# A change to a kernel

A Trainium2 kernel in raw Bass. Each change is traced through the code before it is run; then its result is given, and at the end why.

## The inputs

From the reference program:

~~~python
kernel_name = 'mk_seq_postln_d1_jaxref_r4_5dff55'
~~~

The reference program's inputs, by name, type and shape:

~~~text
L0_attn_x: float32 [4, 1024, 256]
L0_attn_in_proj_w: float32 [768, 256]
L0_attn_in_proj_b: float32 [768]
L0_attn_out_proj_w: float32 [256, 256]
L0_attn_out_proj_b: float32 [256]
L0_ffn_router_weight: float32 [16, 256]
L0_ffn_e_bias: float32 [16]
L0_ffn_gate_w: float32 [16, 128, 256]
L0_ffn_up_w: float32 [16, 128, 256]
L0_ffn_down_w: float32 [16, 256, 128]
L0_ffn_sh_gate_w: float32 [256, 256]
L0_ffn_sh_up_w: float32 [256, 256]
L0_ffn_sh_down_w: float32 [256, 256]
~~~

## The kernel

This version passes the check below. Parts that the changes do not touch are left out, as marked.

~~~python
import concourse.bass as bass
from concourse import mybir
from contextlib import ExitStack
F32 = mybir.dt.float32
F16 = mybir.dt.float16
ALU = mybir.AluOpType
ACT = mybir.ActivationFunctionType
AX = mybir.AxisListType
P = 128
B, S, D = 4, 1024, 256
T = B * S
H, HD = 16, 16
WIN = 64
NE, I, NSH, TOPK = 16, 128, 2, 4
NX = NE + NSH
EPS = 1e-5
CH = 512
NC = T // CH
NT = CH // P
KD = D // P
NH2 = S // CH
WSC = 64.0
BIG = 32768.0
NCB, NHB = 4, 3
HG = 4
NG = H // HG
NR = B * NG
VW = HG * (HD + 1)
MR = 112
SLOTS = [(qc, kt, max(qc * CH, kt * P - WIN)) for qc in range(NH2) for kt in range(S // P)
         if kt * P - WIN < (qc + 1) * CH]
NSL = len(SLOTS)
def max_units():
    units = []
    for t in range(S // P):
        w = min(P * t + P + WIN, S)
        for piece, (lo, hi) in enumerate([(0, min(w, CH)), (CH, w)]):
            if hi > lo:
                n = {1: 1, 2: 2, 3: 2}.get(CH // (hi - lo), HG)
                units += [(t, piece, lo, hi, range(h, h + n)) for h in range(0, HG, n)]
# ... lines 41 to 43 left out
NEEDS = [0, next(u for u, (t, _, _, hi, _) in enumerate(UNITS) if t * P >= CH or hi > CH)]
SECOND = next(u for u, (t, *_) in enumerate(UNITS) if t * P >= CH)
TAIL = 5
def share(slot):
    cols = [(qc + 1) * CH - q0 for qc, _, q0 in SLOTS]
    lo, hi = (NU * sum(cols[:n]) // sum(cols) for n in (slot, slot + 1))
    return [((n - TAIL) % NU, n >= TAIL) for n in range(lo, hi)]
def settle(eng, sem):
    eng.sem_inc(sem, 1)
def wait(eng, sem, value):
    if not (isinstance(value, int) and value <= 0):
        eng.wait_ge(sem, value)
def rounds(eng, n, body):
    body(0, 0, 0)
    body(1, 1, 0)
    with eng.Fori(1, n // 2 - 1) as i:
        body(i * 2, 0, i)
        body(i * 2 + 1, 1, i)
    body(n - 2, 0, n // 2 - 1)
    body(n - 1, 1, n // 2 - 1, last=True)
def attention_moe(nc, x, xT, winT, bqkT, bvr, woutT, bout, rwT, ebias, gwT, uwT, dwT, sgT, suT, sdT, out):
    with ExitStack() as ctx:
        q_dram = nc.dram_tensor("q_dram", [2, B * D // 2, NH2, 2, CH], F16).ap()
        k_dram = nc.dram_tensor("k_dram", [2, B * D // 2, NH2, 2, CH], F16).ap()
        c_dram = nc.dram_tensor("c_dram", [NE, T], F32).ap()
        banks = [ctx.enter_context(nc.psum_tensor(f"bank{i}", [P, CH], F32)) for i in range(8)]
# ... lines 70 to 72 left out
            def sb(name, shape, dt):
                return where.enter_context(nc.sbuf_tensor(prefix + name, shape, dt))
# ... lines 75 to 78 left out
        o_all = keep("o_all", [P, NH2, NR, NT, HG * HD], F32)
        wh = {"g": keep("gh", [P, KD, NX, I], F16), "u": keep("uh", [P, KD, NX, I], F16), "d": keep("dh", [P, NX, D], F16)}
        wl = {"g": keep("gl", [P, KD, NX, I], F16), "u": keep("ul", [P, KD, NX, I], F16), "d": keep("dl", [P, NX, D], F16)}
        norms = norm_memory(keep)
        with ExitStack() as st:
            att = attention_memory(opener(st, "a_"))
        exps = expert_memory(keep)
        program(nc, ctx, banks, ident, proj, att, norms, exps, o_all, wh, wl, q_dram, k_dram, c_dram, x, xT, winT,
                bqkT, bvr, woutT, bout, rwT, ebias, gwT, uwT, dwT, sgT, suT, sdT, out)
def projection_memory(sb):
    stage = sb("stage", [P, KD, 3 * D], F32)
    winh = sb("winh", [P, KD, 3 * D], F16)
    winl = sb("winl", [P, KD, 3 * D], F16)
    bqk = sb("bqk", [P, 4], F32)
    bqs = sb("bqs", [P, 4], F32)
    bv = sb("bv", [P, NG, HG * HD], F32)
    xf = [sb(f"xf{p}", [P, KD, CH], F32) for p in range(2)]
    xh = [sb(f"xh{p}", [P, KD, CH], F16) for p in range(2)]
    xl = [sb(f"xl{p}", [P, KD, CH], F16) for p in range(2)]
    qkf = [sb(f"qkf{m}", [P, CH], F32) for m in range(4)]
    qk16 = [sb(f"qk16{p}", [P, 2, 4, CH], F16) for p in range(2)]
    return xf, xh, xl, qkf, qk16, stage, winh, winl, bqk, bqs, bv
def norm_memory(sb):
    wo = sb("wo", [P, KD, D], F32)
    rwf = sb("rwf", [P, KD, NE], F32)
    rwh = sb("rwh", [P, KD, NE], F16)
    rwl = sb("rwl", [P, KD, NE], F16)
    bo = sb("bo", [P, D], F32)
    eb = sb("eb", [P, NE], F32)
# ... lines 108 to 120 left out
    gt = sb("gt", [P, NT, NE, NE], F16)
    eq = sb("eq", [P, NT, NE, NE], F16)
    lower = sb("lower", [P, NE, NE], F16)
    rank = sb("rank", [P, NT, NE], F32)
    tot = sb("tot", [P, NT], F32)
    cw = sb("cw", [P, NT, NE], F32)
    cT = sb("cT", [NE, CH], F32)
    return wo, rwf, rwh, rwl, bo, eb, On, OnT, xb, x1c, z1, st, mv, ve, rstd, mhalf, th, sc, vm, pr, rk, gt, eq, lower, rank, tot, cw, cT
def attention_memory(sb):
    v_all = sb("v_all", [P, NR, S // P, VW], F32)
    QS = [sb(f"QS{p}", [P, NH2, HG, CH], F16) for p in range(2)]
    KS = [sb(f"KS{p}", [P, NH2, HG // 2, CH], F16) for p in range(2)]
# ... lines 133 to 146 stand in the diff
    cb = [sb(f"cb{i}", [P, CH], F32) for i in range(NCB)]
    sg = [sb(f"sg{i}", [P, CH], F32) for i in range(2)]
    hf = [sb(f"hf{i}", [P, CH], F32) for i in range(2)]
    hh = [sb(f"hh{i}", [P, CH], F16) for i in range(NHB)]
    hl = [sb(f"hl{i}", [P, CH], F16) for i in range(NHB)]
    z2 = sb("z2", [P, NT, D], F32)
    oo = sb("oo", [P, NT, D], F32)
    return x1h, x1l, cb, sg, hf, hh, hl, z2, oo
def program(nc, ctx, banks, ident, proj, att, norms, exps, o_all, wh, wl, q_dram, k_dram, c_dram, x, xT, winT,
            bqkT, bvr, woutT, bout, rwT, ebias, gwT, uwT, dwT, sgT, suT, sdT, out):
# ... lines 157 to 163 stand in the diff
    pre = sems("""w_loaded b_loaded w_hi w_lo bias_done ident_zero ident_done ones_done x_loaded0 x_loaded1 x_hi
        x_split proj_ready qk_f32 qk_hi qk_lo v_done qk_written0 qk_written1 """, "p_")
# ... lines 166 to 172 stand in the diff
        c_done cT_ready cT_done cT_written g_ready u_ready silu_done sc_done h_done hi_done lo_done down_done
        z2_done stats2_done var2_done eps2_done rstd2_done out_ready out_written """, "e_")
    c_loaded = list(sems(" ".join(f"c_loaded{i}" for i in range(NCB)), "e_").values())
    stacked = [[s[f"stacked{half}{p}"] for p in range(2)] for half in range(NH2)]
    negmax = [[s[f"negmax{half}{p}"] for p in range(2)] for half in range(NH2)]
    raw_loaded = [s["raw_loaded0"], s["raw_loaded1"]]
    NM = 6
    pbank = [banks[3 + m % 2] for m in range(4)] + banks[5:7]
    FIRST_S = [[range(*((NU - TAIL) * (n * NM + m + d) // (2 * NM) for d in range(2))) for m in range(NM)]
               for n in range(2)]
    sbank, stbank, otbank, aux = banks[0:3], banks[3:6], banks[6], banks[7]
    NRAW = 2 * KD + 1
# ... lines 185 to 190 stand in the diff
    def nbank(c):
        return banks[0:2] if isinstance(c, int) and c == 0 else banks[6:8]
    LAG = 2
    def kept(c):
        return o_all[:].rearrange("p h (b g) j n -> p (h b) g j n", g=NG)[:, bass.ds(c, 1)].squeeze(1)
    def tiles(a):
        return a[:].rearrange("p j (g n) -> p g j n", g=NG)
    STEPS0 = {2: ["on"], 3: ["ont"], 4: ["y"], 5: ["var"], 6: ["norm"], 7: ["x1t"], 8: ["logits"], 9: ["route0"],
              10: ["route1"], 11: ["route2", "route3"], 12: ["route4"]}
    STEPS = {0: "on", 1: "ont", 3: "y", 4: "var", 6: "norm", 7: "x1t", 9: "logits", 10: "route0", 11: "route1",
             12: "route2", 13: "route3", 14: "route4", 16: "cT"}
    def first_scores(c, m):
        return FIRST_S[c - NC + 2][m] if isinstance(c, int) and c >= NC - 2 else ()
# ... lines 204 to 209 left out
    with nc.Block() as block:
        @block.sync
        def _(sp):
# ... lines 213 to 216 left out
            for k in range(KD):
                sp.dma_start(stage[:, k, :], winT.rearrange("(k p) n -> p k n", p=P)[:, k]).then_inc(pre["w_loaded"], 16)
            sp.dma_start(bqk[:], bqkT).then_inc(pre["b_loaded"], 16)
            sp.dma_start(bv[:].rearrange("p g n -> p (g n)"), bvr.partition_broadcast(P)).then_inc(pre["b_loaded"], 16)
            load_x(1, 1)
            def project(c, p, k, last=False):
                sp.wait_ge(pre["qk_lo"], c * 4 + 4)
                settle(sp, s["settled"])
                for part in range(2):
                    for m in range(4):
                        dst = (q_dram, k_dram)[m // 2][part, bass.ds(k * (D // 2) + (m % 2) * HD * HG, HD * HG), p]
                        sp.dma_start(dst, qk16[p][:, part, m, :])\
                          .then_inc(qk_written[p], 16)
            def stack(G, p, half):
                for e in range(2):
                    for dst, src, n, both_at, one_at in ((QS[p], q_dram, HG // 2, 0, 2 * HD), (KS[p], k_dram, 0, HD, 0)):
                        a = src[:, bass.ds(G * (2 * HD) + e * HD, HD), half].rearrange("s d i t -> s d (i t)")
                        to = dst[:, half, n * e:n * e + 2, :].rearrange("p i t -> p (i t)")
                        at = 64 * e + both_at
                        sp.dma_start(to[at:at + 2 * HD], a).then_inc(stacked[half][p], 16)
                        at = 64 * e + one_at
                        sp.dma_start(to[at:at + HD], a[0]).then_inc(stacked[half][p], 16)
            def load_raw(n, p):
                wait(sp, s["w_lo"], (n - 1) * 3)
                g, u, d = parts(raw[p])
                if isinstance(n, int) and n < NSH:
# ... lines 243 to 245 left out
                    gs, us = (a[:, bass.ds(n - NSH, 1), :].squeeze(1).rearrange("(k p) i -> k p i", p=P)
                              for a in (gwT, uwT))
                    src = dwT[:, bass.ds(n - NSH, 1), :].squeeze(1)
                for kk in range(KD):
                    sp.dma_start(g[:, kk, :], gs[kk]).then_inc(raw_loaded[p], 16)
                    sp.dma_start(u[:, kk, :], us[kk]).then_inc(raw_loaded[p], 16)
                sp.dma_start(d, src).then_inc(raw_loaded[p], 16)
            def put_max(G, p, half):
                sp.wait_ge(s["mT_done"], G * NH2 + half + 1)
                sp.dma_start(QS[p][MR:MR + 1, half, :, :].rearrange("o h t -> o (h t)"), mT[half][:])\
# ... lines 256 to 261 stand in the diff
            stack(0, 0, 0)
            with sp.Fori(1, NC // 2 - 1) as i:
                project(i * 2, 0, i)
                project(i * 2 + 1, 1, i)
            stack(0, 0, 1)
# ... lines 267 to 277 stand in the diff
                put_max(G, p, 1)
                load_raw(G + NSH, p)
                if more:
                    sp.wait_ge(s["st_ready"], G * NST + FIRST * HG)
                    stack(G + 2, p, 0)
                if not last:
                    put_max(G + 1, 1 - p, 0)
# ... lines 285 to 294 stand in the diff
                sp.dma_start(xb[:], x[bass.ds(c * CH, CH), :].rearrange("(j p) n -> p j n", p=P))\
                  .then_inc(f["xb_loaded"], 16)
            def store_c(c):
                sp.wait_ge(f["cT_done"], c + 1)
                sp.dma_start(c_dram[:, bass.ds(c * CH, CH)], cT[:]).then_inc(f["cT_written"], 16)
            def load_c(t, e):
                if e == 0:
                    sp.wait_ge(f["cT_written"], t * 16 + 16)
                    settle(sp, s["settled"])
                wait(sp, f["sc_done"], t * NE + e - NCB + 1)
                sp.dma_start(cb[e % NCB][:], c_dram[e, bass.ds(t * CH, CH)].partition_broadcast(P))\
# ... lines 306 to 317 left out
            def load_xb2(t):
                if not (isinstance(t, int) and t >= NC - 2):
# ... lines 320 to 323 left out
            sp.wait_ge(s["pv_done"], NR * NSL)
            sp.wait_ge(s["o_done"], NR * NH2)
            sp.wait_ge(s["w_lo"], NX * 3)
            chunk(0, first=True)
            with sp.Fori(1, NC - 2) as t:
                chunk(t)
            chunk(NC - 2)
            chunk(NC - 1, last=True)
            sp.wait_ge(f["out_ready"], NC * NT)
            sp.dma_start(out[(NC - 1) * CH:, :].rearrange("(j p) n -> p j n", p=P), oo[:]).then_inc(f["out_written"], 16)
            sp.wait_ge(f["out_written"], 16 * NC)
        @block.gpsimd
# ... lines 336 to 349 stand in the diff
            pool.affine_select(out=ident[:], in_=ident[:], compare_op=ALU.not_equal, fill=1.0, base=0,
                               pattern=[[-1, P]], channel_multiplier=1).then_inc(pre["ident_done"], 1)
            for a in (QS[1], KS[1]):
                pool.memset(a[:], 0.0).then_inc(s["stack_zero"], 1)
            def split_x(c, p):
                pool.wait_ge(pre["x_hi"], c + 1)
                settle(pool, s["settled"])
                pool.tensor_tensor(xl[p][:], xf[p][:], xh[p][:], op=ALU.subtract).then_inc(pre["x_split"], 1)
            def project(c, p, k, last=False):
# ... lines 359 to 369 left out
                project(i * 2 + 1, 1, i)
            project(NC - 2, 0, NC // 2 - 1)
            project(NC - 1, 1, NC // 2 - 1, last=True)
            pool.memset(mhalf[:], -0.5).then_inc(f["consts"], 1)
            pool.memset(lower[:], 1.0).then_inc(f["consts"], 1)
            pool.wait_ge(f["consts"], 2)
            pool.affine_select(out=lower[:], in_=lower[:], compare_op=ALU.is_gt, fill=0.0, base=0,
                               pattern=[[1, NE], [-1, NE]], channel_multiplier=0).then_inc(f["consts"], 1)
            def copy_v(G, p):
# ... lines 379 to 389 stand in the diff
                for j in range(NT):
                    last_ = pool.tensor_tensor(xb[:, j, :], xb[:, j, :], bo[:], op=ALU.add)
                last_.then_inc(f["xb_done"], 1)
            def rstd_(w, c, var, eps, done):
                pool.wait_ge(var, c * NT + NT)
                settle(pool, s["settled"])
                pool.tensor_scalar(ve[w][:], mv[w][:, :, 1], EPS, None, op0=ALU.add).then_inc(eps, 1)
                pool.wait_ge(eps, c + 1)
                pool.tensor_tensor(rstd[w][:], ve[w][:], mhalf[:], op=ALU.pow).then_inc(done, 1)
            def first_norm(c):
                rstd_(0, c, f["var_done"], f["eps_done"], f["rstd_done"])
                pool.wait_ge(f["x1_done"], c * NT + NT)
                settle(pool, s["settled"])
# ... lines 403 to 410 stand in the diff
                add_bo(c)
                second_norm(c - 2)
                first_norm(c)
            second_norm(NC - 2)
            second_norm(NC - 1)
        @block.tensor
        def _(pe):
            def scores(G, p, k, u):
                t, piece, lo, hi, heads = UNITS[u]
                bank = sbank[u % 3]
                for half in range(NH2):
                    if u == NEEDS[half]:
                        pe.wait_ge(stacked[half][p], k * 128 + 128)
                wait(pe, s["max_done"], G * NU + u - 2)
                for n, h in enumerate(heads):
                    at = n * (hi - lo)
                    m0, m1 = max(lo, P * t + WIN), hi
                    mm = pe.matmul(bank[:, at:at + hi - lo], QS[p][0:MR, t // NT, h, t % NT * P:t % NT * P + P],
                                   KS[p][0:MR, piece, h % 2, 0:hi - lo], start=True, stop=(m1 <= m0))
                    if m1 > m0:
                        mm = pe.matmul(bank[:, at + m0 - lo:at + hi - lo], idb[:],
                                       tri[:, m0 - P * t - WIN:m1 - P * t - WIN], start=False, stop=True)
                mm.then_inc(s["s_ready"], 1)
            def scoresT(G, p, k, i, h):
                qc, kt, q0 = SLOTS[i]
                u = i * HG + h
# ... lines 437 to 461 stand in the diff
                pe.wait_ge(s["both_max"], G * NH2 + half + 1)
                if half:
                    pe.wait_ge(s["mT_done"], G * NH2 + 1)
                else:
                    wait(pe, s["o_done"], NH2 * G - 1)
                pe.transpose(aux[0:HG * NT, 0:P], mx[:, 0, half].rearrange("p h t -> p (h t)"), ident[:])\
                  .then_inc(s["mT_ready"], 1)
            def outT(G, qc):
                pe.wait_ge(s["ot_done"], G * NH2 + qc + 1)
                if qc and not (isinstance(G, int) and G == NR - 1):
                    pe.wait_ge(s["mT_done"], (G + 1) * NH2 + NH2)
                else:
                    wait(pe, s["o_done"], G * NH2 + qc)
                for j in range(NT):
                    mm = pe.transpose(aux[:, j * P:j * P + P], OTs[:, j * P:j * P + P], ident[:])
                mm.then_inc(s["ott_ready"], 1)
            def project(c, p, k, last=False):
                pe.wait_ge(pre["x_split"], c + 1)
                for m in range(NM):
                    bank = pbank[m]
# ... lines 482 to 485 left out
                    for half in range(1 if m < 4 else 2):
                        n = 0
                        for w, xx in ((winh, xh[p]), (winh, xl[p]), (winl, xh[p])):
                            for kk in range(KD):
                                if m < 4:
                                    mm = pe.matmul(bank[:], w[:, kk, m * P:m * P + P], xx[:, kk, :],
                                                   start=(n == 0), stop=(n == 5))
                                else:
                                    lo = (2 * (m - 4) + half) * P
                                    mm = pe.matmul(bank[:, half * D:half * D + D], xx[:, kk, lo:lo + P],
                                                   w[:, kk, 2 * D:3 * D], start=(n == 0), stop=(n == 5))
                                n += 1
# ... lines 498 to 505 stand in the diff
                project(i * 2, 0, i)
                project(i * 2 + 1, 1, i)
            project(NC - 2, 0, NC // 2 - 1)
# ... lines 509 to 515 stand in the diff
                    pe.wait_ge(f["on_copied"], c + 1)
                    if isinstance(c, int) and c == 0:
                        pe.wait_ge(s["max_done"], NR * NU)
                    for k in range(KD):
                        wait(pe, f["x1_lo"], c * KD)
                        wait(pe, f["cT_done"], c)
                        for j in range(NT):
                            mm = pe.transpose(nbank(c)[k][:, j * P:j * P + P], On[:, j, k * P:k * P + P], ident[:])
                        mm.then_inc(f["ont_ready"], 1)
                elif what == "y":
                    pe.wait_ge(f["ont_done"], c * KD + KD)
                    for j in range(NT):
                        for k in range(KD):
                            mm = pe.matmul(nbank(c)[j // 2][:, (j % 2) * D:(j % 2) * D + D], OnT[:, k, j * P:j * P + P],
                                           wo[:, k, :], start=(k == 0), stop=(k == KD - 1))
                    mm.then_inc(f["y_ready"], 1)
                elif what == "x1t":
                    pe.wait_ge(f["x1_done"], c * NT + NT)
                    for k in range(KD):
                        for j in range(NT):
                            mm = pe.transpose(nbank(c)[k][:, j * P:j * P + P], x1c[:, j, k * P:k * P + P], ident[:])
                        mm.then_inc(f["x1t_ready"], 1)
                elif what == "logits":
                    pe.wait_ge(f["x1_lo"], c * KD + KD)
                    for j in range(NT):
                        i = 0
                        for a, w in ((x1h, rwh), (x1l, rwh), (x1h, rwl)):
                            for k in range(KD):
                                mm = pe.matmul(nbank(c)[0][:, j * NE:j * NE + NE], a[:, k, bass.ds(c * CH + j * P, P)],
                                               w[:, k, :], start=(i == 0), stop=(i == 5))
                                i += 1
                    mm.then_inc(f["lg_ready"], 1)
                elif what == "cT":
                    pe.wait_ge(f["c_done"], c + 1)
                    for j in range(NT):
                        mm = pe.transpose(nbank(c)[0][0:NE, j * P:j * P + P], cw[:, j, :], ident[:])
                    mm.then_inc(f["cT_ready"], 1)
            pe.wait_ge(f["w_loaded"], 64)
            pe.wait_ge(f["rw_lo"], 1)
            def body(G, p, k, last=False):
                def some_scores(units):
                    for u, ahead in units:
                        if not ahead:
                            scores(G, p, k, u)
                        elif not last:
                            scores(G + 1, 1 - p, k + p, u)
                for i in range(NSL):
                    rest = share(i)
                    for h in range(HG):
                        scoresT(G, p, k, i, h)
                        some_scores(rest[h:h + 1])
                    some_scores(rest[HG:])
                    if i:
                        weighted(G, p, i - 1)
                    if i == MAXT[1]:
                        maxT(G, 1)
                    if i == OTT[1] and not (isinstance(G, int) and G == 0):
                        outT(G - 1, 1)
                    if i == OTT[0]:
                        outT(G, 0)
                    if i == MAXT[0] and not last:
                        maxT(G + 1, 0)
                    if last:
                        for what in STEPS0.get(i, ()):
                            step(0, what)
                weighted(G, p, NSL - 1)
            rounds(pe, NR, body)
            outT(NR - 1, 1)
            def up(t, n):
                N = t * NX + n
                for bank, w, free, ready in ((gbank[n % 2], "g", "silu_done", "g_ready"), (ubank[n % 2], "u", "h_done", "u_ready")):
                    wait(pe, f[free], N - 1)
                    i = 0
                    for ww, xx in ((wh[w], x1h), (wh[w], x1l), (wl[w], x1h)):
                        for k in range(KD):
                            mm = pe.matmul(bank[:], ww[:, k, n, :], xx[:, k, bass.ds(t * CH, CH)],
                                           start=(i == 0), stop=(i == 5))
                            i += 1
                    mm.then_inc(f[ready], 1)
            def down(t, n):
# ... lines 596 to 598 left out
                for j in range(NT):
                    y = ybank[j // 2][:, (j % 2) * D:(j % 2) * D + D]
                    for i, (a, w) in enumerate(((hh, wh["d"]), (hh, wl["d"]), (hl, wh["d"]))):
                        mm = pe.matmul(y, a[n % NHB][:, j * P:j * P + P], w[:, n, :],
                                       start=(n == 0 and i == 0 and j % 2 == 0),
                                       stop=(n == NX - 1 and i == 2), skip_group_check=True)
                mm.then_inc(f["down_done"], 1)
            step(0, "cT")
            pe.wait_ge(f["cT_done"], 1)
            pe.wait_ge(s["exp_done"], NR * NST)
            pe.wait_ge(s["max_done"], NR * NU)
            pe.wait_ge(s["o_done"], NR * NH2)
# ... lines 611 to 623 left out
            chunk(NC - 1, last=True)
            for n in range(NX - LAG, NX):
                down(NC - 1, n)
        @block.scalar
        def _(act):
            def load_x(c, p):
                act.wait_ge(pre["x_split"], c - 1)
                act.dma_start(xf[p][:], xT[:, bass.ds(c * CH, CH)].rearrange("(k p) t -> p k t", p=P))\
                   .then_inc(x_loaded[p], 16)
            def hi_x(c, p, k):
# ... lines 634 to 646 stand in the diff
                if not last:
                    hi_x(c + 1, 1 - p, k + p)
                for m in range(4):
                    act.wait_ge(pre["proj_ready"], c * NM + m + 1)
                    wait(act, pre["qk_lo"], c * 4 - 4 + m + 1)
# ... lines 652 to 657 stand in the diff
                project(i * 2, 0, i)
                project(i * 2 + 1, 1, i)
            project(NC - 2, 0, NC // 2 - 1)
            project(NC - 1, 1, NC // 2 - 1, last=True)
            def split_hi(n, p, k):
                act.wait_ge(raw_loaded[p], (k + 1) * 16 * NRAW)
                for src, dst in zip(parts(raw[p]), split_of(wh, n)):
                    act.mul(dst, src, WSC).then_inc(s["w_hi"], 1)
            def exp(G, p, i, h):
                qc, kt, q0 = SLOTS[i]
                u = i * HG + h
                act.wait_ge(s["st_ready"], G * NST + u + 1)
# ... lines 670 to 692 stand in the diff
                if what == "on":
                    wait(act, f["ont_ready"], c * KD)
                    for j in range(NT):
                        mm = act.copy(On[:, j, :].rearrange("p (g n) -> p g n", g=NG), kept(c)[:, :, j, :])
                    mm.then_inc(f["on_copied"], 1)
                elif what == "ont":
                    for k in range(KD):
                        act.wait_ge(f["ont_ready"], c * KD + k + 1)
                        wait(act, f["y_ready"], c)
                        act.copy(OnT[:, k, :], nbank(c)[k][:]).then_inc(f["ont_done"], 1)
                elif what == "x1t":
                    if isinstance(c, int) and c == 0:
                        act.wait_ge(s["v_copied"], NR)
# ... lines 706 to 717 left out
            def body(G, p, k, last=False):
                for i in range(NSL):
                    for h in range(HG):
                        exp(G, p, i, h)
                    if i == 0 and not (isinstance(G, int) and G == 0):
                        out_copy(G - 1, NH2 - 1)
                    if i == HALF[0] + 1:
                        out_copy(G, 0)
                    if i == HALF[0]:
                        split_hi(G + NSH, p, k + 1)
                    if i == MAXT[1]:
                        mT_copy(G, p, k, 1)
                    if i == MAXT[0] and not last:
                        mT_copy(G + 1, 1 - p, k + p, 0)
                    if last:
                        for what in STEPS0.get(i, ()):
                            step(0, what)
            rounds(act, NR, body)
            out_copy(NR - 1, NH2 - 1)
# ... lines 737 to 758 left out
        def _(dve):
            for a in (QS[0], KS[0]):
# ... lines 761 to 766 left out
            for a in KS:
                dve.memset(a[96:P], 1.0).then_inc(s["stack_const"], 2)
            def smax(G, p, u):
# ... lines 770 to 772 left out
                if u in (0, SECOND):
                    wait(dve, s["mT_ready"], G * NH2 - 1 + (u == SECOND))
                dve.tensor_reduce(mx[:, piece, t // NT, heads[0]:heads[0] + n, t % NT],
                                  sbank[u % 3][:, 0:n * w].rearrange("p (h k) -> p h k", h=n),
                                  AX.X, ALU.max).then_inc(s["max_done"], 1)
            def both(G, half):
                dve.wait_ge(s["max_done"], G * NU + (NU if half else SECOND))
                a, b = (mx[:, n, half, :, 0 if half else NT - 1:NT] for n in range(2))
                dve.tensor_tensor(a, a, b, op=ALU.max).then_inc(s["both_max"], 1)
            def normal(G, qc):
                n = G * NH2 + qc
                dve.wait_ge(s["ott_ready"], n + 1)
                o = aux[:].rearrange("p (j h e) -> p j h e", j=NT, e=32)
                dve.reciprocal(rec[:].unsqueeze(3), o[:, :, :, HD:HD + 1]).then_inc(s["rec_done"], 1)
                dve.wait_ge(s["rec_done"], n + 1)
                dst = o_all[:, qc, bass.ds(G, 1), :, :].squeeze(1)
                for j in range(NT):
                    mm = dve.tensor_tensor(dst[:, j, :].rearrange("p (h d) -> p h d", d=HD), o[:, j, :, 0:HD],
                                           rec[:, j, :].unsqueeze(2).to_broadcast([P, HG, HD]), op=ALU.mult)
                mm.then_inc(s["o_done"], 1)
            def split_lo(n, p):
                for i, (src, hi_, dst) in enumerate(zip(parts(raw[p]), split_of(wh, n), split_of(wl, n))):
                    dve.wait_ge(s["w_hi"], 3 * n + i + 1)
# ... lines 796 to 801 stand in the diff
                        if m == 0:
                            wait(dve, qk_written[p], k * 128)
                        dve.tensor_copy(qk16[p][:, 0, m, :], qkf[m][:]).then_inc(pre["qk_hi"], 1)
                    else:
                        dve.wait_ge(pre["proj_ready"], c * NM + m + 1)
                        for n in range(2):
                            dve.scalar_tensor_tensor(v_all[:, bass.ds(k * NG, NG), p * NT + 2 * (m - 4) + n, 0:HG * HD],
                                                     pbank[m][:, n * D:n * D + D].rearrange("p (g n) -> p g n", g=NG),
                                                     1.0 / WSC, bv[:], op0=ALU.mult, op1=ALU.add)\
                               .then_inc(pre["v_done"], 1)
                    for u in first_scores(c, m):
                        smax(0, 0, u)
            project(0, 0, 0)
            project(1, 1, 0)
            with dve.Fori(1, NC // 2 - 1) as i:
                project(i * 2, 0, i)
                project(i * 2 + 1, 1, i)
# ... lines 819 to 825 stand in the diff
            dve.scalar_tensor_tensor(rwl[:], rwf[:], WSC, rwh[:], op0=ALU.mult, op1=ALU.subtract)\
               .then_inc(f["rw_lo"], 1)
            dve.wait_ge(f["consts"], 3)
            def variance(w, c, z_done, per, stats_done, var_done):
                for j in range(NT):
                    dve.wait_ge(z_done, c * per + j // (NT // per) + 1)
                    dve.bn_stats(st[w][:, j, :], zz[w][:, j, :]).then_inc(stats_done, 1)
                for j in range(NT):
                    dve.wait_ge(stats_done, c * NT + j + 1)
                    settle(dve, s["settled"])
# ... lines 836 to 862 left out
            def route(c, part):
# ... lines 864 to 870 left out
                if part == 0:
                    dve.wait_ge(f["th_done"], c + 1)
                    link(dve.tensor_scalar(th[:], th[:], 0.5, 0.5, op0=ALU.mult, op1=ALU.add))
                    link(dve.tensor_tensor(sc[:], th[:], eb[:].unsqueeze(1).to_broadcast([P, NT, NE]), op=ALU.add))
# ... lines 875 to 914 left out
            def body(G, p, k, last=False):
                for i in range(NSL):
                    for u, ahead in share(i):
                        if not ahead:
                            smax(G, p, u)
                        elif not last:
                            smax(G + 1, 1 - p, u)
                    if i == MAXT[1]:
                        both(G, 1)
                    if i == OTT[1] and not (isinstance(G, int) and G == 0):
                        normal(G - 1, 1)
                    if i == OTT[0]:
                        normal(G, 0)
                    if i == MAXT[0] - 1 and not last:
                        both(G + 1, 0)
                    if i == HALF[0] + 1:
                        split_lo(G + NSH, p)
                    if last:
                        for what in STEPS0.get(i, ()):
                            step(0, what)
            rounds(dve, NR, body)
            normal(NR - 1, NH2 - 1)
# ... lines 937 to 985 left out
def halves_first(a):
    return a.reshape(B, NH2, CH, D).swapaxes(0, 1).reshape(T, D)
def kernel(**inputs):
# ... lines 989 to 993 left out
    def by_dim(a):
        return a.reshape(NG, HG, HD, *a.shape[1:]).swapaxes(1, 2).reshape(a.shape)
# ... lines 996 to 998 left out
    arrays = {
# ... lines 1000 to 1004 left out
        "woutT": g["L0_attn_out_proj_w"].T,
        "bout": g["L0_attn_out_proj_b"],
        "rwT": g["L0_ffn_router_weight"].T,
        "ebias": g["L0_ffn_e_bias"],
# ... lines 1009 to 1024 left out
    return r.results[0]["out"].reshape(NH2, B, CH, D).swapaxes(0, 1).reshape(B, S, D)
~~~

## The check

Each version is built for the chip and then run in the instruction-level simulator with its race detector on. The run must end, and the outputs must be finite and agree with the reference within bounds. A version can fail by a data race, a semaphore race, a deadlock, NaN or inf, wrong values, a read of memory that it has not written, or a refusal by the build. The simulator fills memory that was never written with NaN and refuses most reads of bytes that still belong to an earlier tile. The race detector takes semaphore waits and drains, with what follows from them, as order. Queue order serves between TensorE's matmuls and transposes, except in the row-tile case below; on another engine it does not order a compute instruction's write after an earlier compute instruction's read, whatever the distance. It also counts as data races, when nothing orders them, two engines on one PSUM bank and 32-partition quadrant, reads included; two matmuls from different row tiles of one tiling mode into one bank and quadrant; and two Pool instructions in which different Q7 cores both read or both write the same 16 partitions, the cores being counted from each operand's start partition. A wait on an engine's compute instruction covers its earlier compute instructions. Most reads of SBUF or PSUM bytes last written under another tensor's name are refused, padding included.

## Change 1, to the kernel above

~~~diff
--- before.py
+++ after.py
@@ -133,14 +133,13 @@
     VG = [sb(f"VG{p}", [P, S // P, VW], F32) for p in range(2)]
     idb = sb("idb", [P, P], F16)
     tri = sb("tri", [P, P], F16)
-    triT = sb("triT", [P, P], F16)
     mx = sb("mx", [P, 2, NH2, HG, NT], F32)
     mT = [sb(f"mT{half}", [HG * NT, P], F16) for half in range(NH2)]
     OTs = sb("OTs", [P, CH], F32)
     rec = sb("rec", [P, NT, HG], F32)
     raw = [sb(f"raw{p}", [P, 2 * KD * I + D], F32) for p in range(2)]
-    PT = [[sb(f"PT{p}{h}", [P, CH], F32) for h in range(HG)] for p in range(2)]
-    return v_all, QS, KS, VG, idb, tri, triT, mx, mT, OTs, rec, raw, PT
+    PT = [sb(f"PT{p}", [P, HG, CH], F32) for p in range(2)]
+    return v_all, QS, KS, VG, idb, tri, mx, mT, OTs, rec, raw, PT
 def expert_memory(sb):
     x1h = sb("x1h", [P, KD, T], F16)
     x1l = sb("x1l", [P, KD, T], F16)
@@ -157,7 +156,7 @@
     def sems(names, prefix="a_"):
         return {n: ctx.enter_context(nc.semaphore(prefix + n)) for n in names.split()}
     xf, xh, xl, qkf, qk16, stage, winh, winl, bqk, bqs, bv = proj
-    v_all, QS, KS, VG, idb, tri, triT, mx, mT, OTs, rec, raw, PT = att
+    v_all, QS, KS, VG, idb, tri, mx, mT, OTs, rec, raw, PT = att
     wo, rwf, rwh, rwl, bo, eb, On, OnT, xb, x1c, z1, st, mv, ve, rstd, mhalf, th, sc, vm, pr, rk, gt, eq, lower, rank, tot, cw, cT = norms
     x1h, x1l, cb, sg, hf, hh, hl, z2, oo = exps
     zz = [z1, z2]
@@ -166,7 +165,7 @@
     x_loaded = [pre["x_loaded0"], pre["x_loaded1"]]
     qk_written = [pre["qk_written0"], pre["qk_written1"]]
     s = sems("""zeroed stack_zero tri_done stack_const otb_zero stacked00 stacked01 stacked10 stacked11 negmax00 negmax01 negmax10 negmax11 v_copied s_ready
-        max_done both_max mT_ready mT_done st_ready exp_done pv_done ot_done ott_ready rec_done o_done
+        masked max_done both_max mT_ready mT_done st_ready exp_done pv_done ot_done ott_ready rec_done o_done
         raw_loaded0 raw_loaded1 w_hi w_lo settled""")
     f = sems("""w_loaded consts rw_hi rw_lo on_copied ont_ready ont_done xb_loaded xb_done y_ready z_done
         stats_done var_done eps_done rstd_done x1_done x1t_ready x1_hi x1_lo x1_kept lg_ready th_done route_step
@@ -185,6 +184,7 @@
     NST = NSL * HG
     LAST_OF = [max(u for u in range(NST) if u % 3 == n) for n in range(3)]
     HALF = [max(i for i, sl in enumerate(SLOTS) if sl[0] == qc) for qc in range(NH2)]
+    MASKED = [i for i, (_, kt, q0) in enumerate(SLOTS) if kt * P + WIN > q0]
     FIRST = 1 + max(i for i, (qc, kt, _) in enumerate(SLOTS) if qc == 0 or kt < CH // P)
     MAXT, OTT = [FIRST, 1], [HALF[0] + 3, 2]
     gbank, ubank, ybank = banks[0:2], banks[2:4], banks[4:6]
@@ -256,6 +256,10 @@
                   .then_inc(negmax[half][p], 16)
             project(0, 0, 0)
             project(1, 1, 0)
+            sp.dma_start(wo[:], woutT.rearrange("(k p) n -> p k n", p=P)).then_inc(f["w_loaded"], 16)
+            sp.dma_start(rwf[:], rwT.rearrange("(k p) n -> p k n", p=P)).then_inc(f["w_loaded"], 16)
+            sp.dma_start(bo[:], bout.partition_broadcast(P)).then_inc(f["w_loaded"], 16)
+            sp.dma_start(eb[:], ebias.partition_broadcast(P)).then_inc(f["w_loaded"], 16)
             for p in range(2):
                 sp.wait_ge(qk_written[p], 128)
             sp.wait_ge(s["stack_const"], 4)
@@ -267,11 +271,11 @@
             for n in range(NSH):
                 load_raw(n, n)
             project(NC - 2, 0, NC // 2 - 1)
+            put_max(0, 0, 0)
             project(NC - 1, 1, NC // 2 - 1, last=True)
             for p in range(2):
                 sp.wait_ge(qk_written[p], 128 * (NC // 2))
             stack(1, 1, 0)
-            put_max(0, 0, 0)
             stack(1, 1, 1)
             def body(G, p, k, last=False):
                 more = not (isinstance(G, int) and G >= NR - 2)
@@ -285,10 +289,6 @@
                 if more:
                     sp.wait_ge(s["st_ready"], G * NST + NST)
                     stack(G + 2, p, 1)
-            sp.dma_start(wo[:], woutT.rearrange("(k p) n -> p k n", p=P)).then_inc(f["w_loaded"], 16)
-            sp.dma_start(rwf[:], rwT.rearrange("(k p) n -> p k n", p=P)).then_inc(f["w_loaded"], 16)
-            sp.dma_start(bo[:], bout.partition_broadcast(P)).then_inc(f["w_loaded"], 16)
-            sp.dma_start(eb[:], ebias.partition_broadcast(P)).then_inc(f["w_loaded"], 16)
             rounds(sp, NR, body)
             def load_xb(c):
                 wait(sp, f["z_done"], c * 2)
@@ -336,14 +336,11 @@
         def _(pool):
             pool.memset(idb[:], 0.0).then_inc(s["zeroed"], 1)
             pool.memset(tri[:], 0.0).then_inc(s["zeroed"], 1)
-            pool.memset(triT[:], 0.0).then_inc(s["zeroed"], 1)
-            pool.wait_ge(s["zeroed"], 3)
+            pool.wait_ge(s["zeroed"], 2)
             pool.affine_select(out=idb[:], in_=idb[:], compare_op=ALU.not_equal, fill=BIG, base=0,
                                pattern=[[-1, P]], channel_multiplier=1).then_inc(s["tri_done"], 1)
             pool.affine_select(out=tri[:], in_=tri[:], compare_op=ALU.is_ge, fill=-BIG, base=0,
                                pattern=[[-1, P]], channel_multiplier=1).then_inc(s["tri_done"], 1)
-            pool.affine_select(out=triT[:], in_=triT[:], compare_op=ALU.is_ge, fill=-BIG, base=0,
-                               pattern=[[1, P]], channel_multiplier=-1).then_inc(s["tri_done"], 1)
             pool.memset(ident[:], 0.0).then_inc(pre["ident_zero"], 1)
             pool.memset(v_all[:, :, :, HG * HD:VW], 1.0).then_inc(pre["ones_done"], 1)
             pool.wait_ge(pre["ident_zero"], 1)
@@ -379,11 +376,14 @@
                 wait(pool, s["pv_done"], (G - 1) * NSL)
                 settle(pool, s["settled"])
                 pool.tensor_copy(VG[p][:], v_all[:, bass.ds(G, 1), :, :].squeeze(1)).then_inc(s["v_copied"], 1)
-            def body(G, p, k, last=False):
-                if not last:
-                    copy_v(G + 1, 1 - p)
-            copy_v(0, 0)
-            rounds(pool, NR, body)
+            def mask(G, p, i):
+                qc, kt, q0 = SLOTS[i]
+                w = min((qc + 1) * CH, kt * P + WIN) - q0
+                pool.wait_ge(s["exp_done"], G * NST + (i + 1) * HG)
+                settle(pool, s["settled"])
+                a = PT[(p + i) % 2][:, :, 0:w]
+                pool.affine_select(out=a, in_=a, compare_op=ALU.is_ge, fill=0.0, base=q0 - (kt * P - WIN),
+                                   pattern=[[0, HG], [1, w]], channel_multiplier=-1).then_inc(s["masked"], 1)
             pool.wait_ge(f["w_loaded"], 64)
             def add_bo(c):
                 pool.wait_ge(f["xb_loaded"], c * 16 + 16)
@@ -403,8 +403,16 @@
                 pool.tensor_copy(kept(c), tiles(x1c)).then_inc(f["x1_kept"], 1)
             def second_norm(t):
                 rstd_(1, t, f["var2_done"], f["eps2_done"], f["rstd2_done"])
-            add_bo(0)
-            first_norm(0)
+            def body(G, p, k, last=False):
+                for i in MASKED:
+                    mask(G, p, i)
+                    if i == 2 and not last:
+                        copy_v(G + 1, 1 - p)
+                    if i == HALF[0] and last:
+                        add_bo(0)
+                        first_norm(0)
+            copy_v(0, 0)
+            rounds(pool, NR, body)
             add_bo(1)
             first_norm(1)
             with pool.Fori(2, NC) as c:
@@ -437,25 +445,21 @@
                 if kt == 0 and h == 0:
                     pe.wait_ge(negmax[qc][p], k * 16 + 16)
                 wait(pe, s["exp_done"], G * NST + (u - 2 if u >= 3 else LAST_OF[u] - NST + 1))
-                q1 = (qc + 1) * CH
-                m0, m1 = q0, min(q1, kt * P + WIN)
-                bank = stbank[u % 3]
-                mm = pe.matmul(bank[:, 0:q1 - q0], KS[p][0:MR + 1, kt // NT, h % 2, kt % NT * P:kt % NT * P + P],
-                               QS[p][0:MR + 1, qc, h, q0 - qc * CH:CH], start=True, stop=(m1 <= m0))
-                if m1 > m0:
-                    at = m0 - (kt * P - WIN)
-                    mm = pe.matmul(bank[:, 0:m1 - m0], idb[:], triT[:, at:at + m1 - m0], start=False, stop=True)
-                mm.then_inc(s["st_ready"], 1)
+                pe.matmul(stbank[u % 3][:, 0:(qc + 1) * CH - q0], KS[p][0:MR + 1, kt // NT, h % 2, kt % NT * P:kt % NT * P + P],
+                          QS[p][0:MR + 1, qc, h, q0 - qc * CH:CH], start=True, stop=True).then_inc(s["st_ready"], 1)
             def weighted(G, p, i):
                 qc, kt, q0 = SLOTS[i]
                 if i == 0:
                     pe.wait_ge(s["v_copied"], G + 1)
                 if kt == 0:
                     wait(pe, s["ot_done"], G * NH2 + qc)
-                pe.wait_ge(s["exp_done"], G * NST + (i + 1) * HG)
+                if i in MASKED:
+                    pe.wait_ge(s["masked"], G * len(MASKED) + MASKED.index(i) + 1)
+                else:
+                    pe.wait_ge(s["exp_done"], G * NST + (i + 1) * HG)
                 for h in range(HG):
                     mm = pe.matmul(otbank[32 * h:32 * h + HD + 1, q0 - qc * CH:CH], VG[p][:, kt, h:VW:HG],
-                                   PT[(p + i) % 2][h][:, 0:(qc + 1) * CH - q0], start=(kt == 0),
+                                   PT[(p + i) % 2][:, h, 0:(qc + 1) * CH - q0], start=(kt == 0),
                                    stop=(i in HALF), skip_group_check=True)
                 mm.then_inc(s["pv_done"], 1)
             def maxT(G, half):
@@ -498,8 +502,10 @@
                     mm.then_inc(pre["proj_ready"], 1)
                     for u in first_scores(c, m):
                         scores(0, 0, 0, u)
+                    if last and m == 1:
+                        maxT(0, 0)
             pe.wait_ge(pre["w_lo"], 1)
-            pe.wait_ge(s["tri_done"], 3)
+            pe.wait_ge(s["tri_done"], 2)
             project(0, 0, 0)
             project(1, 1, 0)
             with pe.Fori(1, NC // 2 - 1) as i:
@@ -509,7 +515,6 @@
             project(NC - 1, 1, NC // 2 - 1, last=True)
             pe.wait_ge(pre["qk_f32"], NC * 4)
             pe.wait_ge(pre["v_done"], NC * NT)
-            maxT(0, 0)
             pe.wait_ge(s["otb_zero"], 1)
             def step(c, what):
                 if what == "ont":
@@ -634,13 +639,18 @@
                 act.wait_ge(x_loaded[p], k * 16 + 16)
                 wait(act, pre["proj_ready"], (c - 1) * NM)
                 act.copy(xh[p][:], xf[p][:]).then_inc(pre["x_hi"], 1)
+            hi_x(0, 0, 0)
             act.wait_ge(pre["w_loaded"], 16 * KD)
             act.mul(winh[:], stage[:], WSC).then_inc(pre["w_hi"], 1)
-            hi_x(0, 0, 0)
             act.wait_ge(pre["b_loaded"], 32)
             act.mul(bqs[:, 0:2], bqk[:, 0:2], HD ** -0.5).then_inc(pre["bias_done"], 1)
             act.copy(bqs[:, 2:4], bqk[:, 2:4]).then_inc(pre["bias_done"], 1)
             act.wait_ge(pre["bias_done"], 2)
+            def mT_copy(G, p, k, half):
+                act.wait_ge(s["mT_ready"], G * NH2 + half + 1)
+                if not (isinstance(G, int) and G == 0):
+                    act.wait_ge(negmax[half][1 - p], (k + p) * 16)
+                act.mul(mT[half][:], aux[0:HG * NT, 0:P], -1.0).then_inc(s["mT_done"], 1)
             def project(c, p, k, last=False):
                 if not (isinstance(c, int) and c >= NC - 2):
                     load_x(c + 2, p)
@@ -652,6 +662,8 @@
                     scale = (HD ** -0.5 if m < 2 else 1.0) / WSC
                     act.activation(qkf[m][:], pbank[m][:], ACT.Identity, bias=bqs[:, m:m + 1], scale=scale)\
                        .then_inc(pre["qk_f32"], 1)
+                    if last and m == 1:
+                        mT_copy(0, 0, 0, 0)
             project(0, 0, 0)
             project(1, 1, 0)
             with act.Fori(1, NC // 2 - 1) as i:
@@ -670,23 +682,17 @@
                 if h == 0:
                     wait(act, s["pv_done"], G * NSL + i - 1)
                 w = (qc + 1) * CH - q0
-                act.activation(PT[(p + i) % 2][h][:, 0:w], stbank[u % 3][:, 0:w], ACT.Exp).then_inc(s["exp_done"], 1)
+                act.activation(PT[(p + i) % 2][:, h, 0:w], stbank[u % 3][:, 0:w], ACT.Exp).then_inc(s["exp_done"], 1)
             def out_copy(G, qc):
                 act.wait_ge(s["pv_done"], G * NSL + HALF[qc] + 1)
                 wait(act, s["ott_ready"], G * NH2 + qc)
                 act.copy(OTs[:], otbank[:]).then_inc(s["ot_done"], 1)
-            def mT_copy(G, p, k, half):
-                act.wait_ge(s["mT_ready"], G * NH2 + half + 1)
-                if not (isinstance(G, int) and G == 0):
-                    act.wait_ge(negmax[half][1 - p], (k + p) * 16)
-                act.mul(mT[half][:], aux[0:HG * NT, 0:P], -1.0).then_inc(s["mT_done"], 1)
             act.wait_ge(pre["qk_lo"], NC * 4)
             act.wait_ge(pre["proj_ready"], NC * NM)
             for p in range(2):
                 act.wait_ge(qk_written[p], 128 * (NC // 2))
             for n in range(NSH):
                 split_hi(n, n, 0)
-            mT_copy(0, 0, 0, 0)
             act.wait_ge(f["w_loaded"], 64)
             act.mul(rwh[:], rwf[:], WSC).then_inc(f["rw_hi"], 1)
             def step(c, what):
@@ -796,6 +802,8 @@
                     dve.scalar_tensor_tensor(dst, src, WSC, hi_, op0=ALU.mult, op1=ALU.subtract)\
                        .then_inc(s["w_lo"], 1)
             def project(c, p, k, last=False):
+                if last:
+                    both(0, 0)
                 for m in range(NM):
                     if m < 4:
                         dve.wait_ge(pre["qk_f32"], c * 4 + m + 1)
@@ -819,7 +827,6 @@
             project(NC - 2, 0, NC // 2 - 1)
             project(NC - 1, 1, NC // 2 - 1, last=True)
             dve.memset(otbank[:], 0.0).then_inc(s["otb_zero"], 1)
-            both(0, 0)
             for n in range(NSH):
                 split_lo(n, n)
             dve.wait_ge(f["rw_hi"], 1)
~~~

### Trace

1. Hunks in order.
- `triT` dropped; `PT` becomes two tiles `[P, HG, CH]` F32.
- The unpack is adjusted; semaphore `masked` and list `MASKED` are new.
- SP: the four `w_loaded` loads move to after `project(1, 1, 0)`; `put_max(0, 0, 0)` moves before the last `project`.
- Pool: the `triT` build goes (`zeroed` 2, `tri_done` 2); `mask` is new; `body` holds masks, `copy_v`, and `add_bo(0)`/`first_norm(0)` in the last group.
- PE: `scoresT` loses its mask matmul; `weighted` waits `masked`; `maxT(0, 0)` moves into the last `project` after m=1; the `tri_done` wait becomes 2.
- ACT: `hi_x(0)` moves up; `mT_copy` is defined earlier and called in the last `project`; `exp` indexes the new `PT`.
- DVE: `both(0, 0)` moves to the start of the last `project`.

2. Slots. qc=0 has kt 0..4 with q0 = 0, 64, 192, 320, 448. qc=1 has kt 0..7 with q0 = 512 five times, then 576, 704, 832. So NSL=13, NST=52, HALF=[4,12], FIRST=9, MAXT=[9,1], OTT=[7,2]. `kt * P + WIN > q0` gives MASKED = [0,1,2,3,4,9,10,11,12], nine entries. Slot 8 (kt=3, qc=1) has 448 against 512, so it needs no mask.

3. Does the select keep the same elements? The kept condition is `base + q - p >= 0` with base = q0-(kt*P-WIN). Slot 0: w=64, base 64. Slot 4: w=64, base 0. Slot 9: q0=512, w=64, base 64. Slot 12: q0=832, w=960-832=128, base 0. The old `at` took the same values against triT's `q - p >= 0`. The head step is 0, so all four heads get one mask. `exp` writes 0:(qc+1)*CH-q0, which covers w. An unmasked future score may exceed the row maximum; the exponential may then be above 1, but fill 0.0 replaces it before PE reads it. Same arithmetic.

4. Are PT accesses ordered across ACT, Pool and PE? Mask i waits `exp_done` G*52+(i+1)*4, all four heads. `weighted` waits `masked` G*9+index+1; for slot 9 in G=1 that is 9+5+1=15, and Pool's increments match one per entry. For slots 5..8 it waits `exp_done`. The overwriting `exp(i)` waits `pv_done` G*13+i-1, so weighted i-2 finished, and that had waited for mask i-2. Across groups, G=0 slot 12 uses buffer 0 and G=1 slot 0 uses buffer 1; the alternation holds. Consecutive masks use all 128 partitions, and each Q7 core serves its own 16 of every instruction as the Trainium skill says on GPSIMD, so the cores do not cross. Pool touches only SBUF here. Ordered.

5. Can Pool's new order deadlock? In G, after mask 2, `copy_v(G + 1, 1 - p)` waits `pv_done` G*13: the previous group's weighted products, which precede on PE and depend on masks already issued. It also frees VG[1-p]. PE needs that copy only at slot 0 of G+1. `copy_v` runs for G=0..14, so with the first call `v_copied` reaches 16, as the x1t step waits.

6. Last group: after mask 4 Pool stops in `add_bo(0)` and `first_norm(0)` until `x1_done` 4. Does anything in that chain need mask 9? PE first waits `masked` for slot 9 inside i=10. The chain is ACT "on" i=2, PE/ACT "ont" i=3, PE "y" i=4, DVE "var" i=5 and "norm" i=6. PE's y at i=4 needs only weighted up to 3 before it; masks 0..3 are earlier on Pool. At i=5, weighted 4 needs mask 4, also earlier. DVE's i=5 `split_lo(17)` needs ACT's i=4 `split_hi`. `max_done` NR*NU is complete early: the last group's own units are the first TAIL=5, and share(0) takes 4 and share(1) reaches 8. The `xb` load stands in lines left out; PE's x1t at i=7 in the last body already requires its chain before all `pv_done` can be reached, so it must precede SP's final `pv_done` wait. No cycle.

7. Early `put_max`/`maxT`/`both`. Units per t: 2, 4, 4, 5, then 6, 8, 8, 8: NU=45, SECOND=15. FIRST_S spreads 40 units over two chunks; chunk 6 ends at unit 20. So `both(0, 0)` waiting `max_done` 15 is met by reductions issued earlier on DVE. PE at chunk 7 issues m=0 (units 20..22) and m=1 (23..25; unit 25 waits `max_done` 23, which needs DVE's m=0 part, which needs ACT's m=0 activation). Then `maxT` waits `both_max` 1, already available. ACT's `mT_copy` follows its m=1 activation and waits `mT_ready` 1. SP's `put_max` waits `mT_done` 1. DVE's chunk-7 m=0 needs `qk_written[1]` 384, stores of chunks 1, 3, 5, all issued by SP before `put_max`. No cycle.

8. Memory in that move: `aux` is bank 7, while `pbank` uses 3..6 and `sbank` 0..2, so no bank is shared. `ident` is written by Pool before any `split_x`, and PE waits `x_split`, which covers it. The `mx` half-0 region is not rewritten until group 1, which waits `mT_ready`; group 0's later reductions go to half 1. `put_max` writes QS[0] partition 112, while `scores` reads 0:112. `scoresT` waits `negmax`. Closed.

9. Do the early weight loads overwrite projection tiles? If `proj` is in a released scope (lines 75 to 78 are left out), its bytes are 6144+6144+32+1024+8192+8192+8192+16384 = 54304. `o_all` takes 32768, `wh` 27648 and `wl` 27648, so `norms` starts 88064 bytes up, beyond that region. In either arrangement `wo`, `rwf`, `bo`, `eb` are clear. Readers still wait 64, the full count, as the Trainium skill requires for DMA completion.

10. Aliasing with `exps`: that block totals 63488 bytes, and v_all through VG is 63744, so it stays below `idb`; removing triT shifts only later tiles. x1h and x1l (32768) lie in v_all (34816), guarded by `v_copied` NR.

11. Remaining: `zeroed` and `tri_done` each have two increments and waits of 2. `hi_x(0)` depends only on `x_loaded0`. The other F16 tiles and operands are unchanged.

12. Riskiest is Pool's in-place select on PT, closed by `pe.wait_ge(s["masked"], ...)` and the `pv_done` wait in `exp`; next is the last-group stop, closed by x1 needing nothing after slot 6. The forecast is a pass, with the left-out lines the main doubt.

Verdict before the run: it passes the check (chance of passing: 86 in 100).

### Result

The version passed the check.

## Why change 1 passed

A near version deadlocked:

~~~text
DeadlockException: Deadlock detected!
simulate(): machine quiescent with 55 timeline(s) still parked — deadlock:
  core 0 I-1065: parked on SemWait { wait: SyncWait { sync_type: semaphore, id: 140, ant_name: Some("a_exp_done"), wait_mode: sem_ge_imm, wait_value: Some(820), wait_reg: None }, receive_overhead_ns: 35 }
  core 0 I-3906: parked on SemWait { wait: SyncWait { sync_type: semaphore, id: 166, ant_name: Some("e_x1_done"), wait_mode: sem_ge_imm, wait_value: Some(4), wait_reg: None }, receive_overhead_ns: 29 }
[cut]
~~~

From that version to this one:

~~~diff
--- before.py
+++ after.py
@@ -381,14 +381,8 @@
                 w = min((qc + 1) * CH, kt * P + WIN) - q0
                 pool.wait_ge(s["exp_done"], G * NST + (i + 1) * HG)
+                settle(pool, s["settled"])
                 a = PT[(p + i) % 2][:, :, 0:w]
                 pool.affine_select(out=a, in_=a, compare_op=ALU.is_ge, fill=0.0, base=q0 - (kt * P - WIN),
                                    pattern=[[0, HG], [1, w]], channel_multiplier=-1).then_inc(s["masked"], 1)
-            def body(G, p, k, last=False):
-                for i in MASKED:
-                    mask(G, p, i)
-                    if i == 2 and not last:
-                        copy_v(G + 1, 1 - p)
-            copy_v(0, 0)
-            rounds(pool, NR, body)
             pool.wait_ge(f["w_loaded"], 64)
             def add_bo(c):
@@ -410,6 +404,14 @@
             def second_norm(t):
                 rstd_(1, t, f["var2_done"], f["eps2_done"], f["rstd2_done"])
-            add_bo(0)
-            first_norm(0)
+            def body(G, p, k, last=False):
+                for i in MASKED:
+                    mask(G, p, i)
+                    if i == 2 and not last:
+                        copy_v(G + 1, 1 - p)
+                    if i == HALF[0] and last:
+                        add_bo(0)
+                        first_norm(0)
+            copy_v(0, 0)
+            rounds(pool, NR, body)
             add_bo(1)
             first_norm(1)
~~~

The likeliest place to break was Pool's queue in the last group, where nine masks were joined by the first chunk's `add_bo(0)` and `first_norm(0)`. PE's "x1t" step at slot 7 of that group waits `x1_done` 4, and x1 needs `rstd_done` from `first_norm(0)`. Mask 9 waits `exp_done` 15*52+40 = 820. Exponentials of slot 9 need `scoresT` of slot 9, which PE issues only after its slot-7 steps.

The line that keeps it right is `if i == HALF[0] and last:`. With HALF[0]=4, the norm work runs after mask 4 and before mask 9.

The near version ran all `rounds` first and `add_bo(0)`, `first_norm(0)` afterwards. Its message shows the two ends: a wait for `a_exp_done` 820 (I-1065) and one for `e_x1_done` 4 (I-3906). The engines are not named. They are likely Pool at mask 9 of G=15 and PE at "x1t". PE's only printed wait for `exp_done` 820, at `scoresT` of slot 10, lies beyond the stop.

The deciding rule is program order: each engine issues its queue in order, so a producer placed behind a wait that depends on its own consumer closes a cycle. The added `settle` plays no part in this deadlock.

On a chip. No chip run of this version is shown, and a pass in the simulator leaves that open.

The trace in hindsight. The forecast was right. Step 6 decided it: it followed the slots and asked whether anything needs mask 9 before x1.

Step 7: "chunk 6 ends at unit 20". FIRST_S gives chunk 6 units 0 to 19; unit 20 opens chunk 7.

Step 6: "the last group's own units are the first TAIL=5". This holds as a count of positions in `share`; by `(n - TAIL) % NU` the units taken there are 40 to 44, and the early completion of `max_done` stands.

Steps 6, 9 and 10 rested in part on left-out lines: where `load_xb(0)` is called, and how the memory scopes nest. The run settles, in the simulator, the load placement and the aliasing.

To carry over. When an engine's per-slot work is moved into a queue that also serves another stage's chain, list the last group's waits slot by slot and check that each producer stands before any wait depending on its consumer.
